# A change to a kernel

A Trainium2 kernel in Tile for eight cores. Each change is traced through the code before it is run; then its result is given, and at the end why.

## The inputs

From the reference program:

~~~python
kernel_name = 'mk_seq_postln_d1_jaxref_r8_a4fd52'
_drawn_inputs = setup_float32
def setup_float32(seed: int=0):
    np.random.seed(seed)
    _w = jnp.asarray
    def _L0_attn_setup():
        import jax, jax.numpy as jnp
        import numpy as np
        NUM_HEADS = 16
        EPS = 1e-06
        CHUNK = 128
        key = jax.random.key(0)
        ks = jax.random.split(key, 6)
        B, T, E = (4, 256, 128)
        s = 0.02
        x = jax.random.normal(ks[0], (B, T, E), jnp.float32)
        Wq = jax.random.normal(ks[1], (E, E), jnp.float32) * s
        Wk = jax.random.normal(ks[2], (E, E), jnp.float32) * s
        Wv = jax.random.normal(ks[3], (E, E), jnp.float32) * s
        Wp = jax.random.normal(ks[4], (E, E), jnp.float32) * s
        bp = jnp.zeros((E,), jnp.float32)
        return {'x': x, 'Wq': Wq, 'Wk': Wk, 'Wv': Wv, 'Wp': Wp, 'bp': bp}
    _L0_attn_in = _L0_attn_setup()
    def _L0_ffn_setup():
        import jax, jax.numpy as jnp
        import numpy as np
        DIM = 128
        def _reference_tuple_inner(x, W_r, W_k, W_v, mu_r, mu_k):
            B, T, C = x.shape
            x_prev = jnp.concatenate([jnp.zeros((B, 1, C), x.dtype), x[:, :-1, :]], axis=1)
            xr = mu_r * x + (1.0 - mu_r) * x_prev
            xk = mu_k * x + (1.0 - mu_k) * x_prev
            r = jax.nn.sigmoid(jnp.einsum('btc,dc->btd', xr, W_r))
            k = jnp.einsum('btc,dc->btd', xk, W_k)
            k_act = jnp.square(jax.nn.relu(k))
            out = r * jnp.einsum('btc,dc->btd', k_act, W_v)
            new_state = x[:, -1, :]
            return (out, new_state)
        key = jax.random.key(0)
        ks = jax.random.split(key, 6)
        B, T, C = (8, 256, DIM)
        x = jax.random.normal(ks[0], (B, T, C), dtype=jnp.float32)
        s = 1.0 / np.sqrt(C)
        W_r = jax.random.uniform(ks[1], (C, C), jnp.float32, -s, s)
        W_k = jax.random.uniform(ks[2], (C, C), jnp.float32, -s, s)
        W_v = jax.random.uniform(ks[3], (C, C), jnp.float32, -s, s)
        mu_r = jax.random.uniform(ks[4], (C,), jnp.float32)
        mu_k = jax.random.uniform(ks[5], (C,), jnp.float32)
        return {'x': x, 'W_r': W_r, 'W_k': W_k, 'W_v': W_v, 'mu_r': mu_r, 'mu_k': mu_k}
    _L0_ffn_in = _L0_ffn_setup()
    _d = {'L0_attn_x': _L0_attn_in['x'], 'L0_attn_Wq': _L0_attn_in['Wq'], 'L0_attn_Wk': _L0_attn_in['Wk'], 'L0_attn_Wv': _L0_attn_in['Wv'], 'L0_attn_Wp': _L0_attn_in['Wp'], 'L0_attn_bp': _L0_attn_in['bp'], 'L0_ffn_W_r': _L0_ffn_in['W_r'], 'L0_ffn_W_k': _L0_ffn_in['W_k'], 'L0_ffn_W_v': _L0_ffn_in['W_v'], 'L0_ffn_mu_r': _L0_ffn_in['mu_r'], 'L0_ffn_mu_k': _L0_ffn_in['mu_k']}
    _x0 = _d['L0_attn_x']
    _d['L0_attn_x'] = jax.random.normal(jax.random.fold_in(jax.random.key(0), 1), (16, 512, 128), dtype=_x0.dtype)
    del _x0
    return _d
def setup_float32(seed=0):
    import zlib
    import numpy as np
    out = dict(_drawn_inputs(seed))
    spreads = {'L0_attn_bp': (0.0, 0.1)}
    factors = {'L0_attn_Wq': 8.0,
     'L0_attn_Wk': 8.0,
     'L0_attn_Wv': 8.0,
     'L0_attn_Wp': 8.0,
     'L0_ffn_W_r': 3.154,
     'L0_ffn_mu_r': 6.231}
    for name, (base, spread) in spreads.items():
        noise = np.random.default_rng([zlib.crc32(name.encode()), seed]).standard_normal(out[name].shape)
        drawn = base * np.exp(spread * noise) if base else spread * noise
        out[name] = jnp.asarray(drawn.astype(out[name].dtype))
    for name, factor in factors.items():
        out[name] = (out[name] * factor).astype(out[name].dtype)
    return out
def setup_inputs():
    return {k: jnp.asarray(v).astype(jnp.bfloat16) for k, v in setup_float32(0).items()}
~~~

## The kernel

This version passes the check below.

~~~python
import contextlib
import ml_dtypes
import numpy as np
import concourse.bass as bass
from concourse import mybir
from concourse.libnrt import (
    PhysicalAddress,
    get_dma_mask_from_physical,
    logical_to_physical_core_id,
)
BF = mybir.dt.bfloat16
F32 = mybir.dt.float32
ACT = mybir.ActivationFunctionType
OP = mybir.AluOpType
ENG = mybir.EngineType
PSUM = bass.MemoryType.PSUM
B, T, C = 2, 512, 128
N = 256
U = B * T // N
EPS_LN = 1e-5
EPS_ATT = 1e-6
BIG = 2.0**100
ORDER = """
0.qz1:V 1.qz0:V 0.zb:P 0.xps:P 0.xT:V W.wps:P 1.zb:P W.wT:V 2.qz1:V 3.qz0:V 0.z:P 0.e:A W.vps:P 1.z:P 1.e:A
W.wTv:V 0.vps:P 0.Vp:A 2.vps:P 0.vb:G 1.vps:P 1.Vp:A 1.vb:G 3.vps:P 3.Vp:A 2.zb:P 2.z:P 2.e:A W.go:G 0.phi:V
0.kps:P 3.zb:P 3.z:P 2.Vp:V 1.phi:V 1.qx1:V 1.kps:P 2.phi:V W.mu:G 0.ep:P W.wpp:P W.wpc:V W.bpc:V 0.kt:A
0.spA:P 0.spB:P 0.smB:V 0.smA:V 1.kt:A 1.spA:P 1.smA:V 1.spB:P 1.smB:V 0.qx0:A 3.e:A 3.phi:V 2.kps:P 2.kt:A
0.qx1:S 0.A1:P 0.E3:V 0.E2:A 0.A0:P 0.E0:A 0.E1:V 2.qx0:G 1.qx0:S 1.A0:P 1.E1:V 1.E0:A 1.A1:P 1.E3:V 1.E2:A
3.kps:P 3.kt:A 1.ep:P 0.nd1:P 0.nd2:P 0.rec:V 0.y:V 1.nd1:P 1.nd2:P 1.rec:V 1.y:V 2.vb:G 2.spA:P 2.smA:V
2.spB:P 2.smB:V 0.yps:P 0.yT:A 2.qx1:S 2.A0:P 2.E1:V 2.E3:V 2.E0:A 1.yps:P 1.yT:A 0.hps:P 0.sq:A 0.hs:V 2.E2:A
3.qx0:S 3.vb:G 3.spA:P 3.smA:V 3.spB:P 3.smB:V 1.hps:P 1.hs:A 1.sq:A 0.v1:P 0.s1:V 2.ep:P 2.nd1:P 2.nd2:P
2.rec:V 1.v1:P 1.s1:V 2.y:V 3.qx1:G 3.A0:P 3.E1:V 3.E0:A 3.E3:V 3.E2:A 0.pw1:G 0.R:P 2.yps:P 2.yT:A W.fps:P
W.wf:A 1.pw1:G 1.R:P 1.x1:V 3.ep:P 3.nd1:P 3.nd2:P 2.hps:P 2.hs:A 0.x1:V 0.kr:P 0.th:A 0.kl:A 1.kr:P 1.kl:A
3.rec:V 3.y:V 2.sq:V 2.v1:P 2.s1:V 3.yps:P 3.yT:A 0.ka:V W.late416:P 0.vv:P 3.hps:P 2.pw1:G 2.R:P 1.ka:V 1.vv:P
0.p:V 0.h2:P 3.sq:A 3.v1:P 2.x1:V 2.kr:P 3.s1:V 3.pw1:G W.late352:P 3.R:P 1.th:A 1.p:V 1.h2:P 0.sq2:A 0.l2:V
3.hs:V 2.kl:A 2.ka:V 2.vv:P 3.x1:V 2.th:A 0.pw2:G 0.osb:V 0.snd1:G 2.p:V 1.sq2:A 1.l2:V 3.kr:P 3.kl:V 3.th:A
3.ka:V 1.pw2:G 1.osb:V 2.h2:P 2.sq2:A 2.l2:V 2.pw2:G W.ld:A W.late512:P 3.vv:P 3.p:V W.late512:P W.late192:P
3.h2:P 3.bn:V 3.sq2a:A 2.osb:V 3.bg:V 3.sd:A 3.r2:V 3.osb:V 1.snd3:G
""".split()
NACT = [[1, 1], [1, 1], [1, 1], [1, 1]]
SQM = [0, 0, 1, 0]
QUAD = [0, 0, 1, 1]
REUSE = [0, 0, 1, 0]
def input_shard_spec():
    return {"L0_attn_x": (("core_a", "core_b", "hbm"), None, None)}
def _bf(x):
    return float(np.asarray(x, dtype=ml_dtypes.bfloat16).astype(np.float32))
def _phys(node, logical):
    return logical_to_physical_core_id(logical, node, trn_type="TRN2")
def kernel(tc, ins, outs):
    nc = tc.nc
    out = outs[0]
    x_in = ins["L0_attn_x"]
    group = [list(range(8))]
    g, v, s, pe = nc.gpsimd, nc.vector, nc.scalar, nc.tensor
    with (
        tc.tile_pool(name="const", bufs=1) as cp,
        tc.tile_pool(name="work", bufs=U) as wp,
        tc.tile_pool(name="ps", bufs=8, space=PSUM) as pp,
    ):
        def psum(shape, dt, name):
            return pp.tile(shape, dt, name=name, tag="ps")
        xt = cp.tile([128, 2, C], BF, name="xt")
        xTr = cp.tile([128, (U - 1) * N], BF, name="xTr")
        wn = [cp.tile([128, C], BF, name=f"wn{i}") for i in range(7)]
        vec = cp.tile([128, 1], BF, name="vec")
        mur = cp.tile([128, 2, C], BF, name="mur")
        def load_w(q, i):
            n = ["L0_attn_Wq", "L0_attn_Wk", "L0_attn_Wv", "L0_attn_Wp", "L0_ffn_W_r", "L0_ffn_W_k", "L0_ffn_W_v"][i]
            q.dma_start(out=wn[i][:], in_=ins[n][:])
        nc.sync.dma_start(out=xt[:], in_=x_in[0, 0:N].rearrange("(t p) c -> p t c", p=128))
        load_w(s, 0)
        load_w(nc.sync, 1)
        s.dma_start_transpose(out=xTr[:], in_=x_in[:].rearrange("b t c -> (b t) c")[N:, :])
        load_w(nc.sync, 2)
        for i in (3, 4, 5, 6):
            load_w(nc.sync, i)
        nc.sync.dma_start(out=vec[:], in_=ins["L0_attn_bp"].rearrange("(p o) -> p o", o=1))
        for i, n in enumerate(["L0_ffn_mu_r", "L0_ffn_mu_k"]):
            nc.sync.dma_start(out=mur[:, i], in_=ins[n].rearrange("(o c) -> o c", o=1).to_broadcast([128, C]))
        s.preload_act_table_set("exp_and_others")
        ones = nc.const_aps.tensor(1.0, [128, 1], BF).to_broadcast([128, 512])
        ident = cp.tile([128, 128], BF, name="ident")
        cen = cp.tile([128, 128], BF, name="cen")
        inv = cp.tile([128, 128], BF, name="inv")
        maskL = cp.tile([128, 128], BF, name="maskL")
        maskA = cp.tile([128, 64], BF, name="maskA")
        hm = cp.tile([128, 4], F32, name="hm")
        maskS = cp.tile([128, 16], BF, name="maskS")
        mhalf = cp.tile([128, 4], F32, name="mhalf")
        g.memset(ident[:], 0.0)
        g.affine_select(out=ident[:], in_=ident[:], pattern=[[-1, 128]], compare_op=OP.not_equal, fill=1.0, base=0, channel_multiplier=1)
        v.memset(inv[:], 1.0 / 128)
        v.memset(cen[:], -1.0 / 128)
        v.memset(maskL[:], -BIG)
        v.memset(mhalf[:], -0.5)
        epst = cp.tile([128, 1], F32, name="epst")
        v.memset(epst[:], EPS_LN)
        v.memset(maskA[:], 1.0)
        v.tensor_reduce(
            out=maskS[:].rearrange("p (g j) -> p g j", j=4), in_=ident[:].rearrange("p (g r j) -> p g j r", g=4, j=4),
            axis=mybir.AxisListType.X, op=OP.max,
        )
        g.affine_select(out=maskL[:], in_=maskL[:], pattern=[[0, 2], [1, 64]], compare_op=OP.is_gt, fill=0.0, base=0, channel_multiplier=-1)
        for hf in range(2):
            sl = slice(64 * hf, 64 * hf + 64)
            g.affine_select(out=maskA[sl], in_=maskA[sl], pattern=[[1, 64]], compare_op=OP.is_ge, fill=0.0, base=0, channel_multiplier=-1)
        g.affine_select(out=cen[:], in_=cen[:], pattern=[[-1, 128]], compare_op=OP.not_equal, fill=127.0 / 128, base=0, channel_multiplier=1)
        v.tensor_reduce(out=hm[:], in_=maskS[:].rearrange("p (g j) -> p j g", j=4), axis=mybir.AxisListType.X, op=OP.add)
        qmask = cp.tile([128, 4, N], BF, name="qmask")
        epsr = cp.tile([128, 2, 16, 9], BF, name="epsr")
        g.memset(epsr[:], 0.0)
        g.memset(epsr[0:1, :, :, 8], EPS_ATT)
        g.memset(epsr[32:33, :, :, 8], EPS_ATT - _bf(EPS_ATT))
        maskR = ident[:, 0:64].unsqueeze(1).to_broadcast([128, 8, 64])
        Vp = [cp.tile([128, 2, 16, 10], BF, name=f"Vp{u}") for u in range(U)]
        Vb = [cp.tile([128, 2, 16, 2, 10], BF, name=f"Vb{u}") for u in range(U)]
        x1 = [cp.tile([128, 2 + T], BF, name=f"x1{b}") for b in range(B)]
        recv = [cp.tile([128, 8, N], BF, name=f"recv{u}") for u in range(U)]
        osb = [cp.tile([128, 2, C], BF, name=f"osb{u}") for u in range(U)]
        for u in range(U):
            q = g if u % 2 else v
            g.memset(Vp[u][:, :, :, 8:10], 1.0)
            q.memset(Vb[u][0:64, :, :, 1], 0.0)
            q.memset(Vb[u][64:128, :, :, 0], 0.0)
        for b in range(B):
            g.memset(x1[b][:, 0:2], 0.0)
        wT = cp.tile([128, 3, C], BF, name="wT")
        omu = cp.tile([128, 2, C], BF, name="omu")
        wm = cp.tile([128, 5, C], BF, name="wm")
        wf = cp.tile([128, 5, C], BF, name="wf")
        wpc = cp.tile([128, C], BF, name="wpc")
        bpc = cp.tile([128, 1], F32, name="bpc")
        def copy(e, o, i):
            if e == "A":
                s.copy(out=o, in_=i)
            else:
                (v if e == "V" else g).tensor_copy(out=o, in_=i)
        def scale(e, o, i, sc):
            if e == "A":
                s.activation(out=o, in_=i, func=ACT.Copy, scale=sc)
            else:
                (v if e == "V" else g).tensor_scalar(out=o, in0=i, scalar1=sc, scalar2=None, op0=OP.mult)
        class Weights:
            def wps(self, e):
                self.wps = psum([128, 2, C], BF, "wps")
                for i in range(2):
                    pe.transpose(self.wps[:, i], wn[i][:], ident[:].rearrange("k (g j r) -> k g r j", g=4, j=4))
            def wT(self, e):
                copy(e, wT[:, 0:2], self.wps[:])
            def vps(self, e):
                self.vps = psum([128, C], BF, "wvps")
                pe.transpose(self.vps[:], wn[2][:], ident[:])
            def wTv(self, e):
                copy(e, wT[:, 2], self.vps[:])
            def mu(self, e):
                g.tensor_scalar(out=omu[:], in0=mur[:], scalar1=-1.0, scalar2=1.0, op0=OP.mult, op1=OP.add)
                for i in range(4):
                    g.tensor_tensor(out=wm[:, i], in0=wn[4 + i % 2][:], in1=(mur if i < 2 else omu)[:, i % 2], op=OP.mult)
                g.tensor_scalar(out=wm[:, 4], in0=wn[6][:], scalar1=0.5, scalar2=None, op0=OP.mult)
            def ld(self, e):
                s.preload_act_table_set("sqrt_and_others")
            warm = None
            def go(self, e):
                g.memset(recv[0][0:1, 0, 0:2], 0.0)
            def late(self, e, n):
                self.warm = self.warm or psum([128, 512], F32, "warm")
                pe.matmul(self.warm[:, 0:n], lhsT=inv[:], rhs=ones[:, 0:n], start=True, stop=True)
            def fill(self, e, n):
                pe.matmul(warm[:, 0:n], lhsT=inv[:], rhs=ones[:, 0:n], start=True, stop=True)
            def fps(self, e):
                self.fps = psum([128, 5, C], BF, "fps")
                for i in range(5):
                    pe.transpose(self.fps[:, i], wm[:, i], ident[:])
            def wf(self, e):
                copy(e, wf[:], self.fps[:])
            def wpp(self, e):
                self.wpp = psum([128, 132], F32, "wpp")
                pe.matmul(self.wpp[:, 0:128], lhsT=wn[3][:], rhs=cen[:], start=True, stop=True)
                pe.matmul(self.wpp[:, 128:129], lhsT=cen[:], rhs=vec[:, 0:1], start=True, stop=True)
            def wpc(self, e):
                copy(e, wpc[:], self.wpp[:, 0:128])
            def bpc(self, e):
                copy(e, bpc[:], self.wpp[:, 128:129])
        units = []
        class Unit:
            def __init__(self, u):
                self.u = u
                self.qxs = wp.tile([128, 4, N], BF, name="qx")
                if u:
                    self.xTs = xTr[:, N * (u - 1) : N * u]
                self.a = {}
                self.asb = {}
                x1b = x1[u // 2]
                o = N * (u % 2)
                self.cur, self.prev = x1b[:, 2 + o : 2 + o + N], x1b[:, 1 + o : 1 + o + N]
            def xps(self, e):
                self.xps = psum([128, N], BF, "xps")
                for t in range(2):
                    pe.transpose(self.xps[:, 128 * t : 128 * t + 128], xt[:, t], ident[:])
            def xT(self, e):
                self.xTs = wp.tile([128, N], BF, name="xT")
                copy(e, self.xTs[:], self.xps[:])
            def zb(self, e):
                self.z = psum([128, 2, N], F32, "z")
                pe.matmul(self.z[:], lhsT=inv[:], rhs=ones, start=True, stop=False, skip_group_check=True)
            def z(self, e):
                for i in range(2):
                    pe.matmul(self.z[:, i], lhsT=wT[:, i], rhs=self.xTs[:], start=False, stop=i == 1, skip_group_check=True)
            def e(self, e):
                self.es = wp.tile([128, 2, N], BF, name="e")
                s.activation(out=self.es[:], in_=self.z[:], func=ACT.Exp, bias=-1.0)
            def phi(self, e):
                phi = wp.tile([128, 2, N], BF, name="phi")
                v.scalar_tensor_tensor(out=phi[:], in0=self.es[:], scalar=1.0, in1=self.z[:], op0=OP.min, op1=OP.max)
                self.phq, self.phk = phi[:, 0], phi[:, 1]
                self.sm = wp.tile([128, 4, 16, 9], BF, name="sm")
            def vps(self, e):
                self.vps = psum([128, 2, C], F32, "vps")
                for t in range(2):
                    pe.matmul(self.vps[:, t], lhsT=self.xTs[:, 128 * t : 128 * t + 128], rhs=wT[:, 2], start=True, stop=True)
            def Vp(self, e):
                copy(e, Vp[self.u][:, :, :, 0:8], self.vps[:].rearrange("p t (h e) -> p t h e", e=8))
            def vb(self, e):
                for hf in range(2):
                    sl = slice(64 * hf, 64 * hf + 64)
                    copy(e, Vb[self.u][sl, :, :, hf], Vp[self.u][sl])
            def kps(self, e):
                self.kps = psum([128, 2, C], BF, "kps")
                for t in range(2):
                    pe.transpose(self.kps[:, t], self.phk[:, 128 * t : 128 * t + 128], ident[:])
            def kt(self, e):
                self.kts = wp.tile([128, 2, C], BF, name="kt")
                copy(e, self.kts[:], self.kps[:])
            def qz(self, e, i):
                (v if e == "V" else g).memset(self.qxs[:, 2 * i : 2 * i + 2], 0.0)
            def qx(self, e, i):
                if e == "S":
                    for j in (2 * i, 2 * i + 1):
                        nc.sync.dma_start(out=self.qxs[j::4, j], in_=self.phq[j::4])
                elif e == "A":
                    for j in (2 * i, 2 * i + 1):
                        scale(e, self.qxs[:, j], self.phq, hm[:, j : j + 1])
                else:
                    (v if e == "V" else g).tensor_tensor(
                        out=self.qxs[:, 2 * i : 2 * i + 2], in0=self.phq.unsqueeze(1).to_broadcast([128, 2, N]),
                        in1=qmask[:, 2 * i : 2 * i + 2], op=OP.mult,
                    )
            def prefix(self, js):
                u = self.u
                base = u - u % 2
                sps = psum([128, 2, 16, 9], F32, "sps")
                for jj, j in enumerate(js):
                    m1 = 2 * (u % 2) + j // 2
                    parts = [(units[base + m // 2].kts[:, m % 2], Vp[base + m // 2][:, m % 2, :, 0:9]) for m in range(m1)]
                    if u % 2 and js[0] == 2 and REUSE[u]:
                        parts = [(ident[:], self.sm[:, 0])] + parts[2:]
                    if j % 2:
                        parts.append((self.kts[:, j // 2], Vb[u][:, j // 2, :, 0, 0:9]))
                    for i, (l, r) in enumerate(parts):
                        pe.matmul(sps[:, jj], lhsT=l, rhs=r, start=i == 0, stop=i == len(parts) - 1)
                return sps
            def keep(self, js, sps):
                n = len(js)
                v.tensor_tensor(
                    out=self.sm[:, js[0] : js[0] + n], in0=sps[:, 0:n],
                    in1=maskS[:].unsqueeze(1).unsqueeze(3).to_broadcast([128, n, 16, 9]), op=OP.mult,
                )
            def spA(self, e):
                self.sA = self.prefix((0, 1) if self.u % 2 else (1,))
            def smA(self, e):
                self.keep((0, 1) if self.u % 2 else (1,), self.sA)
            def spB(self, e):
                self.sB = self.prefix((2, 3))
            def smB(self, e):
                self.keep((2, 3), self.sB)
            def A(self, e, pr):
                gs = range(4) if QUAD[self.u] else (2 * pr, 2 * pr + 1)
                masked = [gg for gg in gs if gg % 2 < NACT[self.u][gg // 2]]
                for gg in gs:
                    self.a[gg] = psum([128, 2, 4, 64], F32, "aps")
                for gg in masked:
                    pe.matmul(
                        self.a[gg][:].rearrange("p u j c -> p (u j) c"), lhsT=maskL[:], rhs=maskR, start=True, stop=False, skip_group_check=True
                    )
                for t in range(2):
                    for hf in range(2):
                        t0 = 128 * t + 64 * hf
                        for gg in gs:
                            rows = slice(32 * gg, 32 * gg + 32)
                            pe.matmul(
                                self.a[gg][64 * hf : 64 * hf + 64, t], lhsT=self.phk[rows, t0 : t0 + 64],
                                rhs=self.qxs[rows, :, t0 : t0 + 64], start=gg not in masked, stop=True,
                                tile_position=(32 * gg, 64 * hf), skip_group_check=True,
                            )
            def Ex(self, e, gg):
                self.asb[gg] = wp.tile([128, 2, 4, 64], BF, name=f"asb{gg}")
                s.copy(out=self.asb[gg][:], in_=self.a[gg][:])
            def E(self, e, gg):
                if e == "G":
                    a = self.asb[gg][:].rearrange("p u j c -> p (u j) c")
                    g.tensor_tensor(out=a, in0=a, in1=maskA[:].unsqueeze(1).to_broadcast([128, 8, 64]), op=OP.mult)
                    return
                a = wp.tile([128, 2, 4, 64], BF, name=f"asb{gg}")
                if e == "A":
                    s.activation(out=a[:], in_=self.a[gg][:], func=ACT.Relu)
                else:
                    v.tensor_tensor(
                        out=a[:].rearrange("p u j c -> p (u j) c"), in0=self.a[gg][:].rearrange("p u j c -> p (u j) c"),
                        in1=maskA[:].unsqueeze(1).to_broadcast([128, 8, 64]), op=OP.mult,
                    )
                self.asb[gg] = a
            def weigh(self, heads):
                for h in heads:
                    for t in range(2):
                        pe.matmul(
                            self.nd[64 * t : 64 * t + 64, :, h], lhsT=self.asb[h // 4][:, t, h % 4],
                            rhs=Vb[self.u][:, t, h, :, 0:9], start=False, stop=h == 15, skip_group_check=True,
                        )
            def ep(self, e):
                self.nd = psum([128, 2, 16, 9], F32, "nd")
                pe.matmul(self.nd[:], lhsT=ones[:, 0:128], rhs=epsr[:], start=True, stop=False, skip_group_check=True)
            def nd1(self, e):
                for t in range(2):
                    for hf in (1, 0):
                        t0 = 128 * t + 64 * hf
                        if t0 or self.u % 2:
                            pe.matmul(
                                self.nd[64 * t : 64 * t + 64, hf], lhsT=self.phq[:, t0 : t0 + 64], rhs=self.sm[:, t0 // 64],
                                start=False, stop=False, skip_group_check=True,
                            )
                self.weigh(range(8))
            def nd2(self, e):
                self.weigh(range(8, 16))
            def rec(self, e):
                self.rds = wp.tile([128, 2, 16], F32, name="rd")
                v.reciprocal(out=self.rds[:], in_=self.nd[:, :, :, 8])
            def y(self, e):
                self.ys = wp.tile([128, 2, 16, 8], BF, name="y")
                v.tensor_tensor(
                    out=self.ys[:], in0=self.nd[:, :, :, 0:8], in1=self.rds[:].unsqueeze(3).to_broadcast([128, 2, 16, 8]), op=OP.mult
                )
            def yps(self, e):
                self.yps = psum([128, 2, 2, 64], BF, "yps")
                for hf in range(2):
                    pe.transpose(self.yps[:, :, hf], self.ys[:, hf].rearrange("p h e -> p (h e)"), ident[:])
            def yT(self, e):
                self.yTs = wp.tile([128, N], BF, name="yT")
                copy(e, self.yTs[:], self.yps[:].rearrange("p t h c -> p (t h c)"))
            def hps(self, e):
                self.hps = psum([128, N], F32, "hps")
                pe.matmul(self.hps[:], lhsT=cen[:], rhs=self.xTs[:], start=True, stop=False)
                pe.matmul(self.hps[:], lhsT=wpc[:], rhs=self.yTs[:], start=False, stop=True)
            def sq(self, e):
                self.sqs = wp.tile([128, N], BF, name="sq")
                if SQM[self.u]:
                    (v if e == "V" else g).tensor_tensor(out=self.sqs[:], in0=self.hss[:], in1=self.hss[:], op=OP.mult)
                else:
                    s.activation(out=self.sqs[:], in_=self.hps[:], func=ACT.Square, bias=bpc[:])
            def hs(self, e):
                self.hss = wp.tile([128, N], BF, name="hs")
                if e == "A":
                    s.activation(out=self.hss[:], in_=self.hps[:], func=ACT.Identity, bias=bpc[:])
                else:
                    v.tensor_scalar(out=self.hss[:], in0=self.hps[:], scalar1=bpc[:], scalar2=None, op0=OP.add)
            def v1(self, e):
                self.vr = psum([128, N + 2], F32, "vr")
                for t in range(2):
                    pe.matmul(self.vr[:, N + t : N + t + 1], lhsT=self.sqs[:, 128 * t : 128 * t + 128], rhs=inv[:, 0:1], start=True, stop=True)
            def s1(self, e):
                self.s1s = wp.tile([128, 2], F32, name="s1")
                v.tensor_scalar(out=self.s1s[:], in0=self.vr[:, N : N + 2], scalar1=EPS_LN, scalar2=None, op0=OP.add)
            def pw1(self, e):
                self.r1 = wp.tile([128, 2], BF, name="r1")
                g.tensor_tensor(out=self.r1[:], in0=self.s1s[:], in1=mhalf[:, 0:2], op=OP.pow)
            def R(self, e):
                for t in range(2):
                    pe.matmul(
                        self.vr[:, 128 * t : 128 * t + 128], lhsT=self.r1[:, t : t + 1].to_broadcast([128, 128]), rhs=ident[:],
                        start=True, stop=True,
                    )
            def x1(self, e):
                v.tensor_tensor(out=self.cur, in0=self.vr[:, 0:N], in1=self.hss[:], op=OP.mult)
            def kr(self, e):
                self.kr = psum([128, 2, N], F32, "kr")
                for i in (1, 0):
                    pe.matmul(self.kr[:, i], lhsT=wf[:, 2 + i], rhs=self.prev, start=True, stop=False)
                    pe.matmul(self.kr[:, i], lhsT=wf[:, i], rhs=self.cur, start=False, stop=True)
            def kl(self, e):
                self.kls = wp.tile([128, N], BF, name="kl")
                if e == "A":
                    s.activation(out=self.kls[:], in_=self.kr[:, 1], func=ACT.Relu)
                else:
                    v.tensor_scalar(out=self.kls[:], in0=self.kr[:, 1], scalar1=0.0, scalar2=None, op0=OP.max)
            def ka(self, e):
                self.kas = wp.tile([128, N], BF, name="ka")
                (v if e == "V" else g).tensor_tensor(out=self.kas[:], in0=self.kls[:], in1=self.kls[:], op=OP.mult)
            def th(self, e):
                self.ths = wp.tile([128, N], BF, name="th")
                s.activation(out=self.ths[:], in_=self.kr[:, 0], func=ACT.Tanh, scale=0.5)
            def vv(self, e):
                self.vv = psum([128, N], F32, "vv")
                pe.matmul(self.vv[:], lhsT=wf[:, 4], rhs=self.kas[:], start=True, stop=True)
            def p(self, e):
                self.ps = wp.tile([128, N], BF, name="p")
                v.scalar_tensor_tensor(out=self.ps[:], in0=self.ths[:], scalar=1.0, in1=self.vv[:], op0=OP.add, op1=OP.mult)
            def h2(self, e):
                self.h2 = psum([128, 2, C], F32, "h2")
                curj = self.cur.rearrange("c (p j) -> c j p", j=2)
                pj = self.ps[:].rearrange("c (p j) -> c j p", j=2)
                for j in range(2):
                    pe.matmul(self.h2[:, j], lhsT=curj[:, j], rhs=cen[:], start=True, stop=False)
                    pe.matmul(self.h2[:, j], lhsT=pj[:, j], rhs=cen[:], start=False, stop=True)
            def sq2(self, e):
                self.v2 = wp.tile([128, 2], F32, name="v2")
                for j in range(2):
                    junk = wp.tile([128, C], BF, name="junk")
                    s.activation(out=junk[:], in_=self.h2[:, j], func=ACT.Square, scale=128.0**-0.5, accum_out=self.v2[:, j : j + 1])
            def sq2a(self, e):
                self.v2 = wp.tile([128, 2], F32, name="v2")
                junk = wp.tile([128, C], BF, name="junk")
                s.activation(out=junk[:], in_=self.h2[:, 0], func=ACT.Square, scale=128.0**-0.5, accum_out=self.v2[:, 0:1])
            def bn(self, e):
                self.st = wp.tile([128, 6], F32, name="st")
                v.bn_stats(out=self.st[:], in_=self.h2[:, 1])
            def bg(self, e):
                self.mv = wp.tile([128, 2], F32, name="mv")
                v.bn_aggr(out=self.mv[:], in_=self.st[:])
            def l2(self, e):
                self.l2s = wp.tile([128, 2], F32, name="l2")
                v.tensor_scalar(out=self.l2s[:], in0=self.v2[:], scalar1=EPS_LN, scalar2=None, op0=OP.add)
            def pw2(self, e):
                self.r2 = wp.tile([128, 2], F32, name="r2")
                g.tensor_tensor(out=self.r2[:], in0=self.l2s[:], in1=mhalf[:, 0:2], op=OP.pow)
            def sd(self, e):
                self.sds = wp.tile([128, 2], F32, name="sd")
                s.activation(out=self.sds[:, 0:1], in_=self.v2[:, 0:1], func=ACT.Sqrt, bias=epst[:])
                s.activation(out=self.sds[:, 1:2], in_=self.mv[:, 1:2], func=ACT.Sqrt, bias=epst[:])
            def r2(self, e):
                self.r2 = wp.tile([128, 2], F32, name="r2")
                v.reciprocal(out=self.r2[:], in_=self.sds[:])
            def osb(self, e):
                if e == "A":
                    for j in range(2):
                        scale(e, osb[self.u][:, j], self.h2[:, j], self.r2[:, j : j + 1])
                    return
                v.tensor_tensor(out=osb[self.u][:], in0=self.h2[:], in1=self.r2[:].unsqueeze(2).to_broadcast([128, 2, C]), op=OP.mult)
            def snd(self, e, n):
                for arm in tc.SwitchCoreId([ENG.Pool]):
                    rank = arm.logical % 8
                    base = arm.logical - rank
                    if rank:
                        dst = PhysicalAddress.from_phys(_phys(arm.node_id_4, base), node_id=arm.node_id_4)
                        for u in range(self.u, self.u + n):
                            cc.remote_dma(
                                recv[u][:, rank], osb[u][:].rearrange("p j c -> p (j c)"), remote_sem=cc.sems[u], pid=dst.pnc,
                                routing_id=dst.rid, dma_engine_mask=get_dma_mask_from_physical(int(arm) % 128, dst.phys),
                            )
                    elif self.u == 0:
                        cc.wait_entry_barrier(synchronizes=[r[:] for r in recv])
        units += [Unit(u) for u in range(U)]
        weights = Weights()
        def run(steps):
            for step in steps:
                name, eng = step.split(":")
                who, what = name.split(".")
                arg = ()
                if what[-1].isdigit() and what[:-1] in ("qx", "qz", "A", "E", "Ex", "snd"):
                    what, arg = what[:-1], (int(what[-1]),)
                if what[:4] in ("fill", "late"):
                    what, arg = what[:4], (int(what[4:]),)
                obj = weights if who == "W" else units[int(who)]
                getattr(type(obj), what)(obj, eng, *arg)
        with contextlib.ExitStack() as stack:
            with tc.manual_schedule(engines={ENG.PE, ENG.Activation, ENG.DVE, ENG.Pool}):
                for j in range(4):
                    (g if j % 2 else v).tensor_copy(out=qmask[:, j], in_=hm[:, j : j + 1].to_broadcast([128, N]))
                warm = psum([128, 512], F32, "warm0")
                for _ in range(5):
                    pe.matmul(warm[:], lhsT=ones[:, 0:128], rhs=ones, start=True, stop=True)
                entry = ORDER.index("W.go:G") + 1
                run(ORDER[:entry])
                cc = stack.enter_context(tc.collective(replica_groups=group, shared_outs=[r[:] for r in recv], sems=U))
                run(ORDER[entry:])
            for arm in tc.SwitchCoreId([ENG.Pool, ENG.SP]):
                rank = arm.logical % 8
                base = arm.logical - rank
                if rank == 0:
                    inc = sum(
                        bin(get_dma_mask_from_physical(_phys(arm.node_id_4, base + r), int(arm) % 128)).count("1")
                        for r in range(1, 8)
                    )
                    ov = out[:].rearrange("(r b) (h p j) c -> b h p r (j c)", b=B, h=2, j=2)
                    def own(u):
                        nc.sync.dma_start(out=ov[u // 2, u % 2][:, 0], in_=osb[u][:].rearrange("p j c -> p (j c)"))
                    def others(u):
                        cc.wait_inc(cc.sems[u], inc, acquire=[recv[u][:]])
                        nc.sync.dma_start(out=ov[u // 2, u % 2][:, 1:8], in_=recv[u][:, 1:8])
                    own(0)
                    others(0)
                    own(1)
                    own(2)
                    others(1)
                    others(2)
                    own(3)
                    others(3)
~~~

## The check

Each version is built for the chip and then run in the instruction-level simulator with its race detector on. The run must end, and the outputs must be finite and agree with the reference within bounds. A version can fail by a data race, a semaphore race, a deadlock, NaN or inf, wrong values, a read of memory that it has not written, or a refusal by the build. The simulator fills memory that was never written with NaN and refuses most reads of bytes that still belong to an earlier tile. Tile gives a tile its slot at its first write; tiles of one tag take their slots in the order in which the code first writes them, while other ready work may be reordered; a deadlock over slots is found when the kernel is built.

## Change 1, to the kernel above

~~~diff
--- before.py
+++ after.py
@@ -26,16 +26,16 @@
 0.kps:P 3.zb:P 3.z:P 2.Vp:V 1.phi:V 1.qx1:V 1.kps:P 2.phi:V W.mu:G 0.ep:P W.wpp:P W.wpc:V W.bpc:V 0.kt:A
 0.spA:P 0.spB:P 0.smB:V 0.smA:V 1.kt:A 1.spA:P 1.smA:V 1.spB:P 1.smB:V 0.qx0:A 3.e:A 3.phi:V 2.kps:P 2.kt:A
 0.qx1:S 0.A1:P 0.E3:V 0.E2:A 0.A0:P 0.E0:A 0.E1:V 2.qx0:G 1.qx0:S 1.A0:P 1.E1:V 1.E0:A 1.A1:P 1.E3:V 1.E2:A
-3.kps:P 3.kt:A 1.ep:P 0.nd1:P 0.nd2:P 0.rec:V 0.y:V 1.nd1:P 1.nd2:P 1.rec:V 1.y:V 2.vb:G 2.spA:P 2.smA:V
-2.spB:P 2.smB:V 0.yps:P 0.yT:A 2.qx1:S 2.A0:P 2.E1:V 2.E3:V 2.E0:A 1.yps:P 1.yT:A 0.hps:P 0.sq:A 0.hs:V 2.E2:A
-3.qx0:S 3.vb:G 3.spA:P 3.smA:V 3.spB:P 3.smB:V 1.hps:P 1.hs:A 1.sq:A 0.v1:P 0.s1:V 2.ep:P 2.nd1:P 2.nd2:P
-2.rec:V 1.v1:P 1.s1:V 2.y:V 3.qx1:G 3.A0:P 3.E1:V 3.E0:A 3.E3:V 3.E2:A 0.pw1:G 0.R:P 2.yps:P 2.yT:A W.fps:P
-W.wf:A 1.pw1:G 1.R:P 1.x1:V 3.ep:P 3.nd1:P 3.nd2:P 2.hps:P 2.hs:A 0.x1:V 0.kr:P 0.th:A 0.kl:A 1.kr:P 1.kl:A
-3.rec:V 3.y:V 2.sq:V 2.v1:P 2.s1:V 3.yps:P 3.yT:A 0.ka:V W.late416:P 0.vv:P 3.hps:P 2.pw1:G 2.R:P 1.ka:V 1.vv:P
-0.p:V 0.h2:P 3.sq:A 3.v1:P 2.x1:V 2.kr:P 3.s1:V 3.pw1:G W.late352:P 3.R:P 1.th:A 1.p:V 1.h2:P 0.sq2:A 0.l2:V
-3.hs:V 2.kl:A 2.ka:V 2.vv:P 3.x1:V 2.th:A 0.pw2:G 0.osb:V 0.snd1:G 2.p:V 1.sq2:A 1.l2:V 3.kr:P 3.kl:V 3.th:A
-3.ka:V 1.pw2:G 1.osb:V 2.h2:P 2.sq2:A 2.l2:V 2.pw2:G W.ld:A W.late512:P 3.vv:P 3.p:V W.late512:P W.late192:P
-3.h2:P 3.bn:V 3.sq2a:A 2.osb:V 3.bg:V 3.sd:A 3.r2:V 3.osb:V 1.snd3:G
+3.kps:P 3.kt:A 1.ep:P 0.nds:P 0.nd1:P 0.nd2:P 0.rec:V 0.y:V 1.nds:P 1.nd1:P 1.nd2:P 1.rec:V 1.y:V 2.vb:G
+2.spA:P 2.smA:V 2.spB:P 2.smB:V 0.yps:P 0.yT:A 2.qx1:S 2.A0:P 2.E1:V 2.E3:V 2.E0:A 1.yps:P 1.yT:A 0.hps:P
+0.sq:A 0.hs:V 2.E2:A 3.qx0:S 3.vb:G 3.spA:P 3.smA:V 3.spB:P 3.smB:V 1.hps:P 1.hs:A 1.sq:A 0.v1:P 0.s1:V 2.ep:P
+2.nds:P 2.nd1:P 2.nd2:P 2.rec:V 1.v1:P 1.s1:V 2.y:V 3.qx1:G 3.A0:P 3.E1:V 3.E0:A 3.E3:V 3.E2:A 0.pw1:G 0.R:P
+2.yps:P 2.yT:A W.fps:P W.wf:A 1.pw1:G 1.R:P 1.x1:V 3.ep:P 3.nds:P 3.nd1:P 3.nd2:P 2.hps:P 2.hs:A 0.x1:V 0.kr:P
+0.th:A 0.kl:A 1.kr:P 1.kl:A 3.rec:V 3.y:V 2.sq:V 2.v1:P 2.s1:V 3.yps:P 3.yT:A 0.ka:V W.late416:P 0.vv:P 3.hps:P
+2.pw1:G 2.R:P 1.ka:V 1.vv:P 0.p:V 0.h2:P 3.sq:A 3.v1:P 2.x1:V 2.kr:P 3.s1:V 3.pw1:G W.late352:P 3.R:P 1.th:A
+1.p:V 1.h2:P 0.sq2:A 0.l2:V 3.hs:V 2.kl:A 2.ka:V 2.vv:P 3.x1:V 2.th:A 0.pw2:G 0.osb:V 0.snd1:G 2.p:V 1.sq2:A
+1.l2:V 3.kr:P 3.kl:V 3.th:A 3.ka:V 1.pw2:G 1.osb:V 2.h2:P 2.sq2:A 2.l2:V 2.pw2:G W.ld:A W.late512:P 3.vv:P
+3.p:V W.late512:P W.late192:P 3.h2:P 3.bn:V 3.sq2a:A 2.osb:V 3.bg:V 3.sd:A 3.r2:V 3.osb:V 1.snd3:G
 """.split()
 NACT = [[1, 1], [1, 1], [1, 1], [1, 1]]
 SQM = [0, 0, 1, 0]
@@ -214,7 +214,7 @@
                 phi = wp.tile([128, 2, N], BF, name="phi")
                 v.scalar_tensor_tensor(out=phi[:], in0=self.es[:], scalar=1.0, in1=self.z[:], op0=OP.min, op1=OP.max)
                 self.phq, self.phk = phi[:, 0], phi[:, 1]
-                self.sm = wp.tile([128, 4, 16, 9], BF, name="sm")
+                self.sm = wp.tile([128, 4, 4, 9], BF, name="sm")
             def vps(self, e):
                 self.vps = psum([128, 2, C], F32, "vps")
                 for t in range(2):
@@ -249,22 +249,28 @@
             def prefix(self, js):
                 u = self.u
                 base = u - u % 2
-                sps = psum([128, 2, 16, 9], F32, "sps")
+                sps = psum([128, 2, 4, 9], F32, "sps")
                 for jj, j in enumerate(js):
                     m1 = 2 * (u % 2) + j // 2
-                    parts = [(units[base + m // 2].kts[:, m % 2], Vp[base + m // 2][:, m % 2, :, 0:9]) for m in range(m1)]
-                    if u % 2 and js[0] == 2 and REUSE[u]:
-                        parts = [(ident[:], self.sm[:, 0])] + parts[2:]
-                    if j % 2:
-                        parts.append((self.kts[:, j // 2], Vb[u][:, j // 2, :, 0, 0:9]))
-                    for i, (l, r) in enumerate(parts):
-                        pe.matmul(sps[:, jj], lhsT=l, rhs=r, start=i == 0, stop=i == len(parts) - 1)
+                    for gg in range(4):
+                        ch = slice(32 * gg, 32 * gg + 32)
+                        hs = slice(4 * gg, 4 * gg + 4)
+                        parts = [(units[base + m // 2].kts[:, m % 2, ch], Vp[base + m // 2][:, m % 2, hs, 0:9]) for m in range(m1)]
+                        if u % 2 and js[0] == 2 and REUSE[u]:
+                            parts = [(ident[:, ch], self.sm[:, 0])] + parts[2:]
+                        if j % 2:
+                            parts.append((self.kts[:, j // 2, ch], Vb[u][:, j // 2, hs, 0, 0:9]))
+                        for i, (l, r) in enumerate(parts):
+                            pe.matmul(
+                                sps[ch, jj], lhsT=l, rhs=r, start=i == 0, stop=i == len(parts) - 1,
+                                tile_position=(0, 32 * gg), skip_group_check=True,
+                            )
                 return sps
             def keep(self, js, sps):
                 n = len(js)
                 v.tensor_tensor(
                     out=self.sm[:, js[0] : js[0] + n], in0=sps[:, 0:n],
-                    in1=maskS[:].unsqueeze(1).unsqueeze(3).to_broadcast([128, n, 16, 9]), op=OP.mult,
+                    in1=hm[:].unsqueeze(1).unsqueeze(3).to_broadcast([128, n, 4, 9]), op=OP.mult,
                 )
             def spA(self, e):
                 self.sA = self.prefix((0, 1) if self.u % 2 else (1,))
@@ -320,15 +326,19 @@
             def ep(self, e):
                 self.nd = psum([128, 2, 16, 9], F32, "nd")
                 pe.matmul(self.nd[:], lhsT=ones[:, 0:128], rhs=epsr[:], start=True, stop=False, skip_group_check=True)
-            def nd1(self, e):
+            def nds(self, e):
                 for t in range(2):
                     for hf in (1, 0):
                         t0 = 128 * t + 64 * hf
                         if t0 or self.u % 2:
-                            pe.matmul(
-                                self.nd[64 * t : 64 * t + 64, hf], lhsT=self.phq[:, t0 : t0 + 64], rhs=self.sm[:, t0 // 64],
-                                start=False, stop=False, skip_group_check=True,
-                            )
+                            for gg in range(4):
+                                rows = slice(32 * gg, 32 * gg + 32)
+                                pe.matmul(
+                                    self.nd[64 * t : 64 * t + 64, hf, 4 * gg : 4 * gg + 4], lhsT=self.phq[rows, t0 : t0 + 64],
+                                    rhs=self.sm[rows, t0 // 64], start=False, stop=False, tile_position=(32 * gg, 64 * t),
+                                    skip_group_check=True,
+                                )
+            def nd1(self, e):
                 self.weigh(range(8))
             def nd2(self, e):
                 self.weigh(range(8, 16))
~~~

### Trace

1. Hunks, in order.
 - ORDER: adds `0.nds:P`, `1.nds:P`, `2.nds:P`, `3.nds:P`, each just before that unit's `nd1`. The other steps seem only rewrapped.
 - `phi`: `self.sm` shrinks from [128,4,16,9] to [128,4,4,9] BF, tag sm.
 - `prefix`: `sps` goes from [128,2,16,9] to [128,2,4,9] F32, tag ps. Each matmul is split in four over gg, with output partitions 32gg..32gg+31 and `tile_position=(0, 32 * gg)`.
 - `keep`: the mask changes from `maskS` to `hm`.
 - `ep`/`nd1`: the inter-chunk matmul moves to `nds` and is split in four over gg, with 32 contraction rows at `tile_position=(32 * gg, 64 * t)`, all into the bank of `self.nd`.

2. ORDER parsing. "nds" ends in a letter, so `what[-1].isdigit()` is false and the call is `Unit.nds(obj, "P")`. The name exists, and the attribute `nd` is separate from it. `nds` allocates no tile, so the first-write order in tag ps does not change. `1.ep` comes before `0.nds` as before, and unit 0's nd was seeded by the earlier `0.ep:P`. This closes.

3. Channel layout: does a compact sm hold the right heads? `wps` transposes with `ident` viewed as "k (g j r) -> k g r j", so position 32g+4r+j holds head 4g+j, element r. Quadrant g therefore holds only heads 4g..4g+3, and j is p mod 4. `hm` is the sum over g of `maskS`, whose entry is 1 at p's own (g, j), so hm[p, j] is 1 exactly when p mod 4 is j. The compact entry sm[p, chunk, j, e] is what the old sm held at head 4g+j, and the dropped entries were zeros. The layout is right.

4. `prefix`, first trip: unit 0, `spA`, js=(1,). j=1 gives m1=0+0=0, so parts holds one item, `(self.kts[:, 0, ch], Vb[0][:, 0, hs, 0, 0:9])`. lhsT is [128 tokens, 32] and rhs is [128,4,9], which gives 32 partitions by 36 columns. `sps[ch, 0]` is [32,4,9], so the shapes match. Tokens 64..127 of that Vb half are zero from the memset and `vb` writes tokens 0..63, so the sum is over the first 64 tokens as before.
 Middle trip: unit 1, `spB`, js=(2,3). j=2 has m1=3 and three parts; j=3 has m1=3 plus the Vb part, so four.
 Last trip: unit 3, j=3, gg=3: partitions 96..127, heads 12..15. All indices are in range.

5. Does a later start=True in `sps` destroy an earlier sum? For quadrant gg, the jj=0 group finishes its stop before the jj=1 group starts. The Trainium skill's PSUM page says `first_mm` clears bits, not data, over the bank and the written quadrants. The jj=0 data is complete by then, and other quadrants have their own bits. No partial sum is lost.

6. Could the four matmuls of `prefix` collide in the bank? They contract all 128 partitions, so they occupy all row groups, and they differ only in column position 0, 32, 64, 96. Different column tiles may use one bank at once, on disjoint partitions. Each fits 32 columns, and the output start partition 32gg agrees with the column position. This closes.

7. The REUSE branch, `[(ident[:, ch], self.sm[:, 0])]`, needs `u % 2` and `REUSE[u]`. REUSE is set only for u=2, which is even, so the branch never runs.

8. `keep`: in0 `sps[:, 0:n]` is [128,n,4,9], in1 `hm` is broadcast to the same shape, and out is `sm[:, js[0]:js[0]+n]`. One input is PSUM and one SBUF, which is legal on VectorE. All four quadrants of `sps[:, 0:n]` were written by the gg loop. Even units never write sm[:,0], and `nds` skips it through `if t0 or self.u % 2`. No unwritten read appears.

9. `nds` arithmetic. Unit 0, t=0, hf=1, t0=64: gg=0 takes `self.phq[0:32, 64:128]` and `self.sm[0:32, 1]`, writing nd[0:64, 1, 0:4, 0:9], 36 columns. gg=1 takes rows 32:64 and writes nd[0:64, 1, 4:8]; gg=3 takes rows 96:128 and heads 12:16. The bits were set by `ep` over all 288 columns, so start=False accumulates. Values would be right if the writes landed one at a time. Last trip: unit 3, t=1, hf=0, t0=128, sm chunk 2, output partitions 64:128. Operand start partitions match `(32 * gg, 64 * t)`.

10. `nds` concurrency: what keeps gg=0 and gg=1 apart? gg=0 uses array rows 0..31 and gg=1 rows 32..63, with the same output columns 0..63. These are different row tiles, and the tensor engine page says such matmuls run concurrently, starting about 4 ns apart. Both write `self.nd`, a tile of 2*16*9*4 = 1152 bytes, hence one bank, on partitions 0..63, quadrants 0 and 1. The free columns are disjoint (36..72 against 0..36 within the hf block), but a bank is one RAM per partition.

11. Does an ordering line close that? The PSUM page says two TensorE writes from different row tiles of one tiling mode into one bank and quadrant raise PSUM_COLLISION at four or more fp32 columns; here each writes 36. In-order start and completion does not exclude overlap in time. Tile's bank tracking gives two TensorE instructions only queue order, which does not suffice across row tiles. `skip_group_check=True` adds no wait, and between gg=0 and gg=1 the loop issues nothing else.

12. Contrast with `A`, which also uses `tile_position=(32 * gg, 64 * hf)`: there `self.a[gg] = psum(...)` gives every row tile its own bank, so concurrent row tiles never meet. The old `nd1` matmul contracted all 128 rows, so it was not a row tile beside another. In `nds` that separation is missing.

13. Neighbours. Before `0.nds`, PE runs `1.ep`, a full-row matmul into another unit's nd bank. After `nds`, `weigh` contracts all 128 rows, sharing row groups with every quarter. The exposed pairs lie inside the gg loop, and occur in all units: twelve matmuls for an even unit, sixteen for an odd one. VectorE reads nd only in `rec`, which Tile orders after them.

14. Weighing. Head mapping, masks, shapes, initialisation and the pool order hold, so wrong values, unwritten reads and a slot deadlock are not expected. The first fault met is `0.nds`, where gg=0 and gg=1 write one bank and the same quadrants from different row tiles with nothing between them. The forecast is a failure by PSUM bank conflict. The remaining doubt is whether the checker models row-tile overlap.

Verdict before the run: it fails with a data race (chance of passing: 23 in 100).

### Result

The version failed with a data race.

~~~text
concourse.bass_interp.WorkerRaceCondition: Worker process crashed during simulation: 1 (exit code 1), 2 (exit code 1), 3 (exit code 1), 4 (exit code 1), 5 (exit code 1), 6 (exit code 1), 7 (exit code 1), 8 (exit code 1)
Worker 1 raised bass_rust.PsumBankConflict: PSUM bank conflict (core 0): PE WRITE(nd_297) and the earlier PE WRITE(nd_297) both use PSUM bank 0, partitions 0-31, and nothing orders them: the earlier instruction is PE instruction #286 and engine PE is only synchronized with PE instructions through #240. PSUM collision: two Tensor Engine matmuls from different row tiles (stationary operands at SBUF partitions 0 and 32, tiling mode 32x64) write the same PSUM bank quadrant (partitions 0-63 and 0-63) without ordering. The PE array runs different row tiles of one tiling mode concurrently; on trn2 th [cut]
Prior Instruction I-464 :  PE Matmult out=[dt.float32@nd_297_set+144:[[288, 64], [1, 36]]] in=[dt.bfloat16@sm_272_set+36:[[144, 32], [1, 36]], dt.bfloat16@phi_270_set+64:[[512, 32], [1, 64]]] start_tensor_calc=False stop_tensor_calc=False tile_size=(32, 64) tile_position=(0, 0) ldweights=False  layer=timed_kernel
Current Instruction I-465 :  PE Matmult out=[dt.float32@nd_297_set+180:[[288, 64], [1, 36]]] in=[dt.bfloat16@sm_272_set+4644:[[144, 32], [1, 36]], dt.bfloat16@phi_270_set+16448:[[512, 32], [1, 64]]] start_tensor_calc=False stop_tensor_calc=False tile_size=(32, 64) tile_position=(32, 0) ldweights=False  layer=timed_kernel
Prior Instruction Traceback:
File "kernel.py", line 494, in kernel
run(ORDER[entry:])
File "kernel.py", line 483, in run
getattr(type(obj), what)(obj, eng, *arg)
File "kernel.py", line 336, in nds
pe.matmul(
~~~

## Trying a fix

Steps 10 and 11 found it: I-464 and I-465 are `0.nds` quarters gg=0 and gg=1, row tiles (0, 0) and (32, 0), both writing nd_297 on partitions 0-63 in bank 0, at element offsets 144 and 180, with only queue order between them.

~~~diff
--- before.py
+++ after.py
@@ -87,4 +87,5 @@
         maskA = cp.tile([128, 64], BF, name="maskA")
         hm = cp.tile([128, 4], F32, name="hm")
+        gm = cp.tile([128, 4], F32, name="gm")
         maskS = cp.tile([128, 16], BF, name="maskS")
         mhalf = cp.tile([128, 4], F32, name="mhalf")
@@ -108,4 +109,5 @@
         g.affine_select(out=cen[:], in_=cen[:], pattern=[[-1, 128]], compare_op=OP.not_equal, fill=127.0 / 128, base=0, channel_multiplier=1)
         v.tensor_reduce(out=hm[:], in_=maskS[:].rearrange("p (g j) -> p j g", j=4), axis=mybir.AxisListType.X, op=OP.add)
+        v.tensor_reduce(out=gm[:], in_=maskS[:].rearrange("p (g j) -> p g j", j=4), axis=mybir.AxisListType.X, op=OP.add)
         qmask = cp.tile([128, 4, N], BF, name="qmask")
         epsr = cp.tile([128, 2, 16, 9], BF, name="epsr")
@@ -215,4 +217,9 @@
                 v.scalar_tensor_tensor(out=phi[:], in0=self.es[:], scalar=1.0, in1=self.z[:], op0=OP.min, op1=OP.max)
                 self.phq, self.phk = phi[:, 0], phi[:, 1]
+                self.phg = wp.tile([128, 4, N], BF, name="phg")
+                v.tensor_tensor(
+                    out=self.phg[:], in0=self.phq.unsqueeze(1).to_broadcast([128, 4, N]),
+                    in1=gm[:].unsqueeze(2).to_broadcast([128, 4, N]), op=OP.mult,
+                )
                 self.sm = wp.tile([128, 4, 4, 9], BF, name="sm")
             def vps(self, e):
@@ -333,9 +340,7 @@
                         if t0 or self.u % 2:
                             for gg in range(4):
-                                rows = slice(32 * gg, 32 * gg + 32)
                                 pe.matmul(
-                                    self.nd[64 * t : 64 * t + 64, hf, 4 * gg : 4 * gg + 4], lhsT=self.phq[rows, t0 : t0 + 64],
-                                    rhs=self.sm[rows, t0 // 64], start=False, stop=False, tile_position=(32 * gg, 64 * t),
-                                    skip_group_check=True,
+                                    self.nd[64 * t : 64 * t + 64, hf, 4 * gg : 4 * gg + 4], lhsT=self.phg[:, gg, t0 : t0 + 64],
+                                    rhs=self.sm[:, t0 // 64], start=False, stop=False, skip_group_check=True,
                                 )
             def nd1(self, e):
~~~

`gm` keeps quadrant gg of `phq` and zeroes the other rows, so each `nds` matmul contracts all 128 rows, needs no row tile and still uses the compact `sm`. The sums are unchanged. `phg` costs 2048 bytes per partition for each of four units, and each unit writes it once, so no slot is reused. The new VectorE product needs only `phq` and `gm`. A fault in a later step could still show, since the run stopped at `0.nds`. Chance of passing: 88 in 100.

The patched version passed the check.

The run confirms that full-row contraction through `phg` ends the conflict and hides no second fault. The patched version was not run on a chip. The patch cures the fault: the compact `sm` and the 36-column products stay, while the 32-row contraction and the overlap of row tiles in `nds` are given up, for one more VectorE product and one more tile per unit, and once for `gm` and its reduction. The printed code shows no other place to mend: `A` has separate banks, `prefix` has column tiles.

## Why change 1 failed

The deciding rule is on the Trainium skill's PSUM page: different row tiles of one tiling mode can run at the same time, and may not write one bank and quadrant unordered. Queue order between two TensorE instructions does not suffice there. Before the change, the single matmul in `nd1` contracted all 128 rows, so no second row tile existed.

The chip has this hazard too: the PSUM page measured error 1004 at four or more fp32 columns. This kernel on a chip: not run.

The trace in hindsight. The forecast was right, and steps 10 and 11 decided it.

Step 13 is false in two places. One is "VectorE reads nd only in `rec`". `y` reads it too, through `in0=self.nd[:, :, :, 0:8]`. This does not touch the finding. The same step's counts hold: 3*4=12 matmuls for an even unit and 4*4=16 for an odd one. The other is "The exposed pairs lie inside the gg loop": between the two hf trips of one t, gg=3 and then gg=0 write the same bank and quadrants from different row tiles, so the same rule covers them; the message does not name them. The patched version removes these pairs as well, since its `nds` has no row tiles.

The result settles the doubt in step 14: the checker does model overlap of row tiles.

To carry over. When a full-row matmul is split into pieces on different 32-row tiles, check whether any two pieces from different row tiles write the same PSUM bank and quadrant with only queue order between them. Disjoint free columns of the output do not protect them. A separate PSUM tile for each row tile, as in `A`, does; so does a contraction over all 128 rows with the unwanted rows zeroed.
